# A change to a kernel

A Trainium2 kernel in raw Bass. Each change is traced through the code before it is run; then its result is given, and at the end why.

## The inputs

From the reference program:

~~~python
kernel_name = 'mk_recurrent_d2_jaxref_r8_9f4800'
~~~

The reference program's inputs, by name, type and shape:

~~~text
L0_attn_in_features: float32 [4, 1024, 128]
L0_attn_W_q: float32 [128, 128]
L0_attn_W_k: float32 [128, 128]
L0_attn_W_v: float32 [128, 128]
L0_attn_W_o: float32 [128, 128]
L0_ffn_W1: float32 [512, 128]
L0_ffn_b1: float32 [512]
L0_ffn_W2: float32 [128, 512]
L0_ffn_b2: float32 [128]
L0_ffn_scale: float32 []
L1_attn_Wq: float32 [128, 128]
L1_attn_Wk: float32 [128, 128]
L1_attn_Wv: float32 [128, 128]
L1_attn_Wg: float32 [128, 128]
L1_ffn_router_w: float32 [8, 128]
L1_ffn_router_b: float32 [8]
L1_ffn_fc1_w: float32 [8, 512, 128]
L1_ffn_fc1_b: float32 [8, 512]
L1_ffn_fc2_w: float32 [8, 128, 512]
L1_ffn_fc2_b: float32 [8, 128]
L1_ffn_layer_scale: float32 [8, 128]
~~~

## The kernel

This version passes the check below. Parts that the changes do not touch are left out, as marked.

~~~python
from contextlib import ExitStack
import numpy as np
import concourse.bass as bass
from concourse import mybir
F32 = mybir.dt.float32
BF16 = mybir.dt.bfloat16
I32 = mybir.dt.int32
ALU = mybir.AluOpType
ACT = mybir.ActivationFunctionType
AX = mybir.AxisListType
P = 128
B, S, D = 4, 1024, 128
H, DH = 16, 8
NT = S // P
NTILES = B * NT
HALF = 512
FF = 512
FC = FF // P
QUADS = H // 4
ROWS = 64
VW = 32
# ... lines 22 to 25 left out
Q_PARTS, K_PARTS = {"hi": 0, "mid": 1, "lo": 2}, {"hi": 2, "mid": 1, "lo": 0}
PAIRED = ((0, slice(0, 3 * DH), slice(0, 3 * DH)), (3 * DH, slice(0, 2 * DH), slice(DH, 3 * DH)),
          (5 * DH, slice(0, DH), slice(2 * DH, 3 * DH)))
NE = 8
# ... lines 30 to 32 left out
SLOTS = SLOT_TILES * P
ALL_SLOTS = NE * SLOTS
NO_SLOT = ALL_SLOTS
ROW = D + 2
BUFS = 3
# ... lines 38 to 40 left out
def linker(engine, semaphore, base):
    count = [0]
# ... lines 43 to 48 left out
class Space:
    def __init__(self, nc):
        self.nc, self.stack = nc, ExitStack()
    def __enter__(self):
        self.stack.__enter__()
        return self
    def __exit__(self, *e):
        return self.stack.__exit__(*e)
    def sb(self, name, shape, dt=F32):
        return self.stack.enter_context(self.nc.sbuf_tensor(name, shape, dt))
    def psum(self, name):
        return self.stack.enter_context(self.nc.psum_tensor(name, [P, 8, HALF], F32))
    def sem(self, name):
        return self.stack.enter_context(self.nc.semaphore(name))
class Groups:
    def __init__(self, m):
        self.q, self.k = m.sb("q_groups", [P, QUADS, 2, S], BF16), m.sb("k_groups", [P, QUADS, 2, S], BF16)
        self.zeroed = m.sem("groups_zeroed")
# ... lines 67 to 72 stand in the diff
    def clear(self, engine, t):
        engine.memset(t[:, :, :, :].rearrange("p s a f -> p (s a f)").bitcast(F32), 0.0).then_inc(self.zeroed, 1)
    def load_first(self, sp, A, b, s):
        for half in range(2):
# ... lines 77 to 80 left out
        for half in range(2):
# ... lines 82 to 86 left out
class SecondLayer:
    def __init__(self, m, kept_until):
        self.w_out, self.w_proj, self.w_vg = m.sb("w_outC", [P, D]), m.sb("w_projC", [P, 4, P]), m.sb("w_vgC", [P, 2, P])
        self.w_router, self.b_router = m.sb("w_routerC", [P, NE]), m.sb("b_routerC", [P, NE])
        self.ident, self.same_head = m.sb("identC", [P, P]), m.sb("same_headC", [P, P])
        self.tables = m.sb("tablesC", [P, 4, S])
        self.eps, self.power, self.warm = m.sb("epsC", [P, NT]), m.sb("powC", [P, NT]), m.sb("warmC", [P, NT])
# ... lines 94 to 100 stand in the diff
        self.x1, self.xn = m.sb("x1C", [P, NT, D]), m.sb("xnC", [P, NT, D])
        names = ("const init den_loaded rden_ready rden_stored in_loaded heads_loaded gated head_ready s_done x1_half x1_ready stats "
                 "moments var_ready rstd_ready xn_ready turned xnT_ready").split()
        self.sems = {"x1_stored": kept_until.x1_stored, **{n: m.sem(n + "C") for n in names}}
    def consts(self):
        return [(self.w_out, "w_outT"), (self.w_proj, "w_proj1"), (self.w_router, "w_routerT"), (self.w_vg, "w_vg1"),
                (self.tables, "tables1"), (self.same_head, "same_head")]
    def load_u(self, sp, A, b):
        sp.dma_start(self.u[:, :, :], A["u"][b + 1].rearrange("(t p) c -> p t c", p=P)).then_inc(self.sems["in_loaded"], 16)
    def load_x(self, sp, A, b):
        sp.dma_start(self.x[:, :, :], A["x"][b].rearrange("(t p) c -> p t c", p=P)).then_inc(self.sems["in_loaded"], 16)
    def load_heads(self, sp, A, b):
# ... lines 113 to 118 stand in the diff
        self.heads_stored, self.slots_cleared = [m.sem(f"out_storedB{c}") for c in range(2)], m.sem("slots_clearedB")
        self.second_stored, self.x1_stored = [m.sem(f"storedC{i}") for i in range(2)], m.sem("x1_storedC")
        self.inside_stored, self.diag_stored = ([m.sem(f"{n}_storedD{i}") for i in range(2)] for n in ("out", "diag"))
        self.sums_stored = [m.sem(f"sums_storedD{s}") for s in range(QUADS)]
    def wait_rows(self, engine):
        for i in range(2):
            engine.wait_ge(self.rows_stored[i], 16 * 15 * (B // 2))
# ... lines 126 to 137 stand in the diff
        for i in range(2):
            engine.wait_ge(self.inside_stored[i], 64 * B * QUADS // 2)
            engine.wait_ge(self.diag_stored[i], 16 * 2 * B * QUADS)
class TokenOrder:
    def __init__(self, m):
        self.causal, self.before, self.rank = m.sb("causalD", [P, P]), m.sb("beforeR", [P, P], BF16), m.sb("rankR", [P, NE])
        self.loaded = m.sem("constR")
# ... lines 145 to 147 left out
class ExpertBuffers:
    def __init__(self, m):
        self.ident = m.sb("identE", [P, P])
        self.x = m.sb("xE", [P, BUFS, SLOT_TILES, ROW])
        self.fc1, self.fc2 = m.sb("fc1E", [P, BUFS, FF]), m.sb("fc2E", [P, BUFS, FC, D])
        self.b1, self.b2, self.ls = m.sb("b1E", [P, BUFS, FC]), m.sb("b2E", [P, BUFS, D]), m.sb("lsE", [P, BUFS, D])
        self.x_in, self.w_in = ([m.sem(f"{n}E{i}") for i in range(BUFS)] for n in ("x_in", "w_in"))
    def load_ident(self, sp, A):
        sp.dma_start(self.ident[:, :], A["ident"]).then_inc(self.x_in[0], 16)
    def load_x(self, sp, A, e):
        sp.dma_start(self.x[:, e % BUFS], A["slot_x"][e * SLOTS:(e + 1) * SLOTS, :].rearrange("(t p) c -> p t c", p=P)
                     ).then_inc(self.x_in[e % BUFS], 16)
    def load_weights(self, sp, A, e):
        i = e % BUFS
        for dst, src in ((self.fc1[:, i, :], A["fc1T"][e]), (self.b1[:, i, :], A["fc1_b"][e]), (self.fc2[:, i], A["fc2T"][e]),
                         (self.b2[:, i, :], A["fc2_b"][e:e + 1].broadcast_to((P, D))),
                         (self.ls[:, i, :], A["ls"][e:e + 1].broadcast_to((P, D)))):
            sp.dma_start(dst, src).then_inc(self.w_in[i], 16)
# ... lines 166 to 173 left out
def project_and_ffn(nc, A, groups, kept_until):
    LOW, HIGH = slice(0, P // 2), slice(P // 2, P)
    with Space(nc) as m:
# ... lines 177 to 186 left out
        stat, mom, held = m.sb("statA", [P, NT, 6]), m.sb("momA", [P, NT, 2]), m.sb("heldA", [P, 1])
# ... lines 188 to 190 left out
        roped, rest = m.sb("ropedA", [P, 2, S]), m.sb("restA", [P, 2, S])
# ... lines 192 to 195 left out
        hi, mid, lo = (m.sb(n, [P, 2, 2, S], BF16) for n in ("hiA", "midA", "loA"))
        vaug = m.sb("vaugA", [P, 2, NT, H, VW])
        u = m.sb("uA", [P, 2, NT, D])
        loaded, ready = m.sem("constA"), m.sem("initA")
        x_loaded, stats, moments = m.sem("x_loadedA"), m.sem("statsA"), m.sem("momentsA")
# ... lines 201 to 205 left out
        hi_ready, rest_ready = m.sem("hi_readyA"), m.sem("rest_readyA")
        mid_ready, lo_ready = m.sem("mid_readyA"), m.sem("lo_readyA")
        h_done, gelu_done, u_done, u_ready = (m.sem(n) for n in ("h_doneA", "gelu_doneA", "u_doneA", "u_readyA"))
        stored, aug_stored = kept_until.rows_stored, m.sem("aug_storedA")
# ... lines 210 to 212 left out
        halves = [slice(half * HALF, half * HALF + HALF) for half in range(2)]
# ... lines 214 to 219 left out
                def store_parts(b, name, part):
                    for j, (layer, rows) in enumerate((("q0", Q_ROWS), ("k0", K_ROWS))):
                        for r in rows[name]:
                            sp.dma_start(A[layer][b, DH * r:DH * r + DH].rearrange("r h s -> (r h) s"),
                                         part[:, b % 2, j, :]).then_inc(stored[b % 2], 16)
# ... lines 225 to 480 left out
def attention(nc, A, groups, second, kept_until):
    NQ = B * QUADS
# ... lines 483 to 497 left out
    AHEAD, DELAY = 16, 4
    RING, BANKS = 4, 3
    LAG, DEEP = 5, 16
    def stream(x):
        first = [(x + 2, g) for g in range(AHEAD)]
        after = [(x + 1, g) for g in range(AHEAD, UNITS)] + first[:DELAY] + [(x + 1, None)] + first[DELAY:]
        return [u for u in after if u[0] < NQ]
    prologue = [(0, g) for g in range(AHEAD)] + stream(-1)
    order = prologue + [u for x in range(NQ) for u in stream(x)]
# ... lines 507 to 512 left out
    with Space(nc) as m:
        ps = m.psum("psB")
        mxb = [ps[:, i, :] for i in range(RING)]
        st = [ps[:, RING + i, :] for i in range(BANKS)]
        pv = ps[:, 7, :]
# ... lines 518 to 528 stand in the diff
        st_done, exp_done, pv_done = (m.sem(n) for n in ("st_doneB", "exp_doneB", "pv_doneB"))
        out_kept, out_stored = m.sem("out_keptB"), kept_until.heads_stored
# ... lines 531 to 534 left out
        halves = [slice(HALF * i, HALF * i + HALF) for i in range(2)]
        fours = [slice(4 * i, 4 * i + 4) for i in range(2)]
        half = [slice(ROWS * i, ROWS * i + ROWS) for i in range(2)]
        with nc.Block() as block:
            @block.sync
            def _(sp):
                def load(x):
# ... lines 542 to 544 left out
                    sp.dma_start(v[:, s, :, :], A["v0"][b].rearrange("p (t f) -> p t f", t=NT)[
                        :, :, s * 4 * VW:(s + 1) * 4 * VW]).then_inc(in_loaded[s], 16)
                def place(x):
                    for part in range(2):
# ... lines 549 to 559 stand in the diff
                    sp.dma_start(second.den[:, b, :], A["o0"][b, :, DH, :].rearrange("h (c i) -> h c i", i=P)
                                 ).then_inc(g2["den_loaded"], 16)
# ... lines 562 to 566 left out
                kept_until.wait_rows(sp)
# ... lines 568 to 572 left out
                for x in range(NQ):
# ... lines 574 to 585 left out
                    else:
# ... lines 587 to 592 left out
                        second.load_heads(sp, A, 1)
                        second.load_x(sp, A, 1)
# ... lines 595 to 601 stand in the diff
                        second.load_heads(sp, A, 0)
                    if x + QUADS < NQ:
                        sp.wait_ge(pv_done, SLOTS_B * (x + 1))
                        load(x + QUADS)
            @block.vector
            def _(dve):
                def reciprocals(b):
                    dve.wait_ge(g2["den_loaded"], 16 * (b + 1))
# ... lines 610 to 615 stand in the diff
                    if (x, g) == (SCALED, None):
# ... lines 617 to 643 left out
                x1, gate, xn, stat, mom, rstd = second.x1, second.gate, second.xn, second.stat, second.mom, second.rstd
# ... lines 645 to 665 left out
            def _(pool):
# ... lines 667 to 674 left out
                def split_maxima(x):
# ... lines 676 to 683 left out
                    nc.gpsimd.tensor_tensor(lower, lower, top[:, par, :], ALU.subtract).then_inc(split, 1)
# ... lines 685 to 696 left out
            def _(act):
                def keep(x, c):
# ... lines 699 to 705 stand in the diff
                nc.scalar.activation(second.warm[:, :], second.eps[:, :], ACT.Exp)
                for x in range(NQ):
                    for e, (j, heads) in enumerate(steps):
                        n = UNITS * x + e
                        w = slot_width(j) * len(heads)
                        if n >= DEEP:
                            act.wait_ge(pv_done, read_up_to(n - DEEP))
                        act.wait_ge(st_done, n + 1)
                        nc.scalar.activation(probs[:, n % DEEP, 0:w], st[n % BANKS][:, 0:w], ACT.Exp,
                                             scale=DH ** -0.5).then_inc(exp_done, 1)
# ... lines 716 to 725 left out
            def _(pe):
# ... lines 727 to 733 left out
                def for_maximum(x, g):
# ... lines 735 to 743 left out
                    def score(i):
                        hq = heads[i]
# ... lines 746 to 757 left out
                def for_products(x, e):
# ... lines 759 to 767 left out
                    def score(i):
                        hq = heads[i]
# ... lines 770 to 832 left out
                for x in range(NQ):
                    todo = stream(x)
                    pe.wait_ge(neg_placed[x % 2], PLACED * (x // 2 + 1))
                    for e, (j, heads) in enumerate(steps):
# ... lines 837 to 846 left out
                        if x == NQ - 1 and e == PROJECT_AT:
                            output_projection()
                        if x == NQ - 1 and e == TURN_AT:
                            turn_rows()
# ... lines 851 to 857 stand in the diff
        w_router, b_router, same_head = second.w_router, second.b_router, second.same_head
# ... lines 859 to 869 stand in the diff
        names = ("shift_ready projected vg_done v_kept g_kept router_done logits_ready terms_ready roped_ready hi_ready rest_ready mid_ready "
                 "lo_ready k_roped k_turned k_kept sum_done state_ready inter_done inter_kept").split()
        g = {**second.sems, **{n: m.sem(n + "C") for n in names}}
        stored = kept_until.second_stored
        STORES = SECOND_STORES
        LOADS = 16 * 2
        halves = [slice(half * HALF, half * HALF + HALF) for half in range(2)]
# ... lines 877 to 879 left out
        with nc.Block() as block:
# ... lines 881 to 886 stand in the diff
                sp.dma_start(A["rden"][B - 1].rearrange("h (c i) -> h c i", i=P), rden[:, B - 1, :]).then_inc(g["rden_stored"], 16)
                order.load(sp, A)
                def pair(it, last):
                    x1_out = [[as_held(A[n][bass.ds(it * 2 + i + 1, 1)]) for n in ("x1", "xn1")]
# ... lines 891 to 895 left out
                    k_rows = [{n: split_rows(A["k1"], it * 2 + i, r) for n, r in K_PARTS.items()} for i in range(2)]
                    count = [{n: in_register(sp, turn(it, i)(per, extra)) for n, per, extra in (
                        ("v_kept", 2, 2), ("x1_ready", 2, 4), ("g_kept", 2, 2),
                        ("xn_ready", NT, 2 * NT), ("hi_ready", 2, 2), ("mid_ready", 2, 2), ("lo_ready", 2, 2),
# ... lines 900 to 906 stand in the diff
                        for s in range(GROUPS_AHEAD):
                            groups.load_second(sp, A, 0, s)
# ... lines 909 to 912 left out
                    for i in range(2):
# ... lines 914 to 916 left out
                        sp.wait_ge(g["v_kept"], count[i]["v_kept"])
                        sp.dma_start(vd[i], v[:, i]).then_inc(stored[i], 16)
                        if not last:
                            sp.wait_ge(g["x1_ready"], count[i]["x1_ready"])
                            second.load_u(sp, A, b + 2)
                            second.load_x(sp, A, b + 2)
                        if not last or i == 0:
                            sp.wait_ge(g["xn_ready"], count[i]["xn_ready"])
                            sp.dma_start(x1_out[i][0], x1[:, :, :]).then_inc(g["x1_stored"], 16)
                            sp.dma_start(x1_out[i][1], xn[:, :, :]).then_inc(g["x1_stored"], 16)
                        sp.wait_ge(g["g_kept"], count[i]["g_kept"])
                        sp.dma_start(gd[i], gate1[:, i]).then_inc(stored[i], 16)
                        sp.wait_ge(g["hi_ready"], count[i]["hi_ready"])
# ... lines 930 to 939 stand in the diff
                    pair(it, False)
                pair(B // 2 - 1, True)
            @block.vector
            def _(dve):
                nc.vector.memset(state[:, 0, :], 0.0).then_inc(g["init"], 1)
                for i in range(2):
                    dve.sem_inc(stored[i], 1)
                dve.sem_inc(g["x1_stored"], 1)
                dve.sem_inc(g["logits_ready"], 1)
                def heads(at):
                    dve.wait_ge(g["heads_loaded"], at(LOADS, LOADS))
                    for half, c in enumerate(halves):
                        nc.vector.tensor_tensor(headT[:, c], oT[:, c], scale[:, c], ALU.mult).then_inc(g["head_ready"], 1)
# ... lines 953 to 971 left out
                def pair(it, last):
# ... lines 973 to 1005 left out
            def _(pool):
# ... lines 1007 to 1018 left out
                def pair(it, last):
                    for i in range(2):
                        at = turn(it, i)
                        def rope(half):
# ... lines 1023 to 1025 left out
                            for j, ready in ((1, "k_roped"), (0, "roped_ready")):
                                nc.gpsimd.tensor_tensor(roped[:, j, halves[half]], terms[:, half, 2 * j, :],
                                                        terms[:, half, 2 * j + 1, :], ALU.add).then_inc(g[ready], 1)
                        rope(0)
                        if not last or i == 0:
                            deviation(turn(it, i + 1))
                        rope(1)
# ... lines 1033 to 1044 stand in the diff
                pair(B // 2 - 1, True)
# ... lines 1046 to 1052 stand in the diff
                    nc.scalar.copy(xnT[:, i, halves[half]], ps[:, half, :]).then_inc(g["xnT_ready"], 1)
                def pair(it, last):
                    for i in range(2):
# ... lines 1056 to 1065 stand in the diff
                            nc.scalar.activation(gate[:, :, :], u[:, :, :], ACT.Silu).then_inc(g["gated"], 1)
                        act.wait_ge(stored[i], it * (16 * STORES) + 1)
                        for half, t4 in enumerate(fours):
# ... lines 1069 to 1181 left out
def routing(nc, A, m, counts, L, order):
    TK = 2 * NTILES
    before, rank, loaded = order.before, order.rank, order.loaded
# ... lines 1185 to 1191 left out
    first = m.sb("firstR", [P, 2, NTILES])
# ... lines 1193 to 1202 left out
    weight = m.sb("weightR", [P, 2, NTILES])
# ... lines 1204 to 1218 left out
    def choose(dve, counts_read, counts_at):
# ... lines 1220 to 1250 left out
        for kk in range(2):
# ... lines 1252 to 1328 left out
        ready()
# ... lines 1330 to 1338 stand in the diff
    COUNT_AT = 2 * SLOTS_D
    FIRST_SCATTER, SCATTERS = 3, 6
    wide = [(hq, t) for t in (7, 6, 5) for hq in range(4)]
# ... lines 1342 to 1346 left out
        half = (i + 1) % 2
# ... lines 1348 to 1351 left out
    with Space(nc) as m:
# ... lines 1353 to 1356 left out
        causal, loaded = order.causal, order.loaded
        ones = m.sb("onesD", [P, VW])
        q, k, in_loaded = groups.q, groups.k, groups.loaded
# ... lines 1360 to 1367 stand in the diff
        score_filled, score_read = m.sem("score_filledD"), m.sem("score_readD")
# ... lines 1369 to 1375 stand in the diff
        IN_BEFORE, IN = 16 * 5 * B, 16 * 4 * len(PAIRED)
        def diag_before(group):
            return 4 * (group // 2) - (1 if group % 2 == 0 else 0)
# ... lines 1379 to 1382 left out
        with nc.Block() as block:
            @block.sync
            def _(sp):
                def load_values(b):
                    sp.dma_start(v[:, b % 2, :, 0:D], A["v1"][b].rearrange("p (t c) -> p t c", c=D)).then_inc(v_loaded[b % 2], 16)
# ... lines 1388 to 1400 stand in the diff
                            expert.load_weights(sp, A, e)
                    if n == BANKS - 6:
                        sp.wait_ge(scattered, 16 * 2 * NT * B)
                        for e in range(BUFS):
# ... lines 1405 to 1423 stand in the diff
                        sp.wait_ge(po_done, 2 * n)
                        load_values(n // (4 * QUADS) + 1)
            @block.vector
            def _(dve):
# ... lines 1428 to 1454 left out
                for g in range(NQ):
                    b, s = divmod(g, QUADS)
                    if b:
                        dve.wait_ge(sums_stored[s], 16 * b)
# ... lines 1459 to 1470 left out
            @block.gpsimd
# ... lines 1472 to 1487 stand in the diff
                    scatter(i)
                pool.wait_ge(scattered, 16 * 2 * NT * B)
            @block.scalar
            def _(act):
                def add_wide(n, s, hq, t):
                    act.wait_ge(score_filled, n + 1)
                    src, unit = score[n % SCORE_RING][:, 0:P * t], 4 * (t - 1) + hq
                    nc.scalar.activation(src, src, ACT.Abs, accum_out=sums[:, s, unit:unit + 1]).then_inc(score_read, 1)
                def keep_counts(n):
                    act.wait_ge(score_filled, n + 1)
                    nc.scalar.copy(counts[:, :, :].rearrange("p b f -> p (b f)"), score[n % SCORE_RING]).then_inc(score_read, 1)
# ... lines 1499 to 1505 left out
                def keep_bank(n):
                    group = n // 4
# ... lines 1508 to 1533 left out
            def _(pe):
# ... lines 1535 to 1548 left out
                def piece_parts(n):
                    half, pair, units = pieces[n % PIECES]
                    return len(units) if units else 4
                def piece_part(n, s, i):
                    half, pair, units = pieces[n % PIECES]
# ... lines 1554 to 1558 left out
                    else:
                        hq, t = units[i]
# ... lines 1561 to 1580 left out
                def diagonal_sums(n):
                    group, pair = divmod(n - 1, 2)
                    if pair == 0:
                        g, later = divmod(group, 2)
# ... lines 1585 to 1594 left out
                for beat in range(AHEAD + 3 * BANKS + 2):
                    g, j = divmod(beat, SLOTS_D)
                    b, s = divmod(g, QUADS)
                    if g < NQ:
# ... lines 1599 to 1604 left out
                        hq, t = wide[j]
# ... lines 1606 to 1618 left out
                    if beat >= AHEAD:
                        bank, step = divmod(beat - AHEAD, 3)
                        if step == 0 and bank < BANKS:
                            inside(2 * bank)
# ... lines 1623 to 1629 stand in the diff
    GELUS = 2 * FC
    with Space(nc) as m:
# ... lines 1632 to 1637 left out
        to = m.sb("toE", [P, 2, SLOT_TILES], I32)
# ... lines 1639 to 1642 left out
        sums, diag = m.sb("sumsE", [P, 2, QUADS, U, 4]), m.sb("diagE", [P, 2, P])
        gate1 = m.sb("gate1E", [P, 2, NT, D])
        outT = m.sb("outTE", [P, S])
# ... lines 1646 to 1655 stand in the diff
        y_biased, y_scaled, shared_ready, z_ready = (m.sem(n) for n in ("y_biasedE", "y_scaledE", "shared_readyE", "z_readyE"))
# ... lines 1657 to 1662 left out
        moe_ready, silued, prod_ready, done, stored = (m.sem(n) for n in ("moe_readyE", "siluedE", "prod_readyE", "doneE", "storedE"))
        WEIGHTS, RETS, SENT, DEN_STEPS, RET_STEPS = 16 * 5, 16 * 5, 16 * SLOT_TILES, 4, 9
        with nc.Block() as block:
            @block.sync
            def _(sp):
# ... lines 1668 to 1674 left out
                def load_rows(b):
# ... lines 1676 to 1681 stand in the diff
                load_retention(1)
                for e in range(NE):
# ... lines 1684 to 1690 left out
                    if e == 4:
                        for b in range(B):
                            sp.dma_start(x1[:, b], A["x1"][b].rearrange("p (t c) -> p t c", c=D)).then_inc(x1_loaded, 16)
# ... lines 1694 to 1704 left out
            def _(pool):
                for e in range(NE):
                    for t in range(SLOT_TILES):
                        pool.wait_ge(z_ready, SLOT_TILES * e + t + 1)
                        pool.indirect_dma_start(A["back"], bass.IndirectOffsetOnAxis(ap=to[:, e % 2, t:t + 1], axis=0),
                                                z[:, e % 2, t, :], None, bounds_check=2 * N - 1,
                                                oob_is_err=False).then_inc(sent[e % 2], 16)
# ... lines 1712 to 1795 left out
            def _(dve):
# ... lines 1797 to 1880 left out
                def last_expert():
                    e = NE - 1
                    i, at, first = e % BUFS, e % 2, 2 * e
# ... lines 1884 to 1917 left out
                def result(b):
                    dve.wait_ge(gated_ready, b + 1)
                    for half, t4 in enumerate(fours):
                        dve.wait_ge(silued, 2 * b + half + 1)
                        V.tensor_tensor(rows[1][:, b, t4, :], gated[:, b, t4, :], gate[:, b % 2, t4, :], ALU.mult).then_inc(prod_ready, 1)
                    for half, t4 in enumerate(fours):
                        dve.wait_ge(prod_ready, 2 * b + half + 1)
                        V.tensor_tensor(res[:, b, t4, :], rows[1][:, b, t4, :], x1[:, b, t4, :], ALU.add).then_inc(done, 1)
# ... lines 1926 to 1931 left out
def program(nc, A):
# ... lines 1933 to 1945 stand in the diff
    i = np.arange(S, dtype=f)
    d = np.arange(DH)
    sign = np.where(d % 2 == 0, -1.0, 1.0)
    ang0 = np.minimum(i, 255)[:, None] * (10000.0 ** (-2.0 * (d // 2) / DH))[None, :]
    rows = lambda a: np.tile(a.T, (H, 1))
# ... lines 1951 to 1979 left out
def layouts(inp):
# ... lines 1981 to 1986 left out
    q1, k1, v1, g1 = (t["L1_attn_W" + n] for n in "qkvg")
# ... lines 1988 to 2011 left out
    A = {n: nc.dram_tensor(n, a.shape, mybir.dt.from_np(a.dtype), kind="ExternalInput").ap() for n, a in arrays.items()}
    for n, (shape, dt) in SCRATCH.items():
        A[n] = nc.dram_tensor(n, shape, dt).ap()
# ... lines 2015 to 2024 left out
~~~

## The check

Each version is built for the chip and then run in the instruction-level simulator with its race detector on. The run must end, and the outputs must be finite and agree with the reference within bounds. A version can fail by a data race, a semaphore race, a deadlock, NaN or inf, wrong values, a read of memory that it has not written, or a refusal by the build. The simulator fills memory that was never written with NaN and refuses most reads of bytes that still belong to an earlier tile. The race detector takes semaphore waits and drains, with what follows from them, as order. Queue order serves between TensorE's matmuls and transposes, except in the row-tile case below; on another engine it does not order a compute instruction's write after an earlier compute instruction's read, whatever the distance. It also counts as data races, when nothing orders them, two engines on one PSUM bank and 32-partition quadrant, reads included; two matmuls from different row tiles of one tiling mode into one bank and quadrant; and two Pool instructions in which different Q7 cores both read or both write the same 16 partitions, the cores being counted from each operand's start partition. A wait on an engine's compute instruction covers its earlier compute instructions. Most reads of SBUF or PSUM bytes last written under another tensor's name are refused, padding included.

## Change 1, to the kernel above

~~~diff
--- before.py
+++ after.py
@@ -67,6 +67,7 @@
         self.loaded = [m.sem(f"groups_loaded{s}") for s in range(QUADS)]
         self.masks = [m.sb(n, [P, 2, P], BF16) for n in ("chooseB", "hideB", "hide_laterB")]
         self.masks_loaded = m.sem("masks_loaded")
+        self.mx, self.mx2 = m.sb("mxB", [P, 2, 2, 2, NT]), m.sb("mx2B", [P, 2, 2, 2, NT // 2])
     def load_masks(self, sp, A):
         for t, name in zip(self.masks, ("choose", "hide", "hide_later")):
             sp.dma_start(t[:], A[name]).then_inc(self.masks_loaded, 16)
@@ -94,7 +95,7 @@
         self.den, self.rden = m.sb("denC", [P, B, P]), m.sb("rdenC", [P, B, P])
         self.oT, self.scale = m.sb("oTC", [P, S]), m.sb("scaleC", [P, S])
         self.x, self.u, self.gate = m.sb("xC", [P, NT, D]), m.sb("uC", [P, NT, D]), m.sb("gateC", [P, NT, D])
-        self.headT = m.sb("headTC", [P, S])
+        self.headT, self.last_out = m.sb("headTC", [P, S]), m.sb("last_outC", [P, HALF])
         self.stat, self.mom, self.held = m.sb("statC", [P, NT, 6]), m.sb("momC", [P, NT, 2]), m.sb("heldC", [P, 1])
         self.var, self.rstd = m.sb("varC", [P, NT]), m.sb("rstdC", [P, NT])
         self.xnT = m.sb("xnTC", [P, 2, S])
@@ -113,6 +114,28 @@
         for dst, src in ((self.oT, A["o0"][b, :, 0:DH, :]), (self.scale, A["rden"][b][:, None, :].broadcast_to((H, DH, S)))):
             sp.dma_start(dst[:, :], src).then_inc(self.sems["heads_loaded"], 16)
 HEAD_STORES, SECOND_STORES = 16 * 4, 6 + 3
+def store_heads(sp, A, x, c, held, stored):
+    b, s = divmod(x, QUADS)
+    for hq in range(4):
+        sp.dma_start(A["o0"][b, 4 * s + hq, :, c * HALF:(c + 1) * HALF], held[VW * hq:VW * hq + 2 * DH, :]).then_inc(stored[c], 16)
+class LastParts:
+    def __init__(self, m):
+        self.held = m.sb("last_parts", [P, 2 * 2 * NT * ROW])
+        self.rest = self.held[:, 0:2 * S].rearrange("p (j s) -> p j s", j=2)
+        self.mid, self.lo = (self.held[:, i * S:i * S + S].bitcast(BF16).rearrange("p (j s) -> p j s", j=2) for i in (2, 3))
+        self.ready, self.stored = m.sem("last_lo_ready"), m.sem("last_parts_stored")
+    def rows(self):
+        return [self.held[:, i * 2 * NT * ROW:(i + 1) * 2 * NT * ROW].rearrange("p (k t c) -> p k t c", k=2, t=NT) for i in range(2)]
+    def results(self):
+        return self.held[:, 0:B * NT * D].rearrange("p (b t c) -> p b t c", b=B, t=NT)
+    def form_lo(self, nc):
+        for j in range(2):
+            ins = nc.gpsimd.tensor_tensor(self.lo[:, j, :], self.rest[:, j, :], self.mid[:, j, :], ALU.subtract)
+        ins.then_inc(self.ready, 1)
+    def store(self, sp, A, name, part):
+        for layer, parts in (("q1", Q_PARTS), ("k1", K_PARTS)):
+            r, j = DH * parts[name], 0 if layer == "q1" else 1
+            sp.dma_start(A[layer][B - 1, :, r:r + DH, :], part[:, j, :]).then_inc(self.stored, 16)
 class KeptUntil:
     def __init__(self, m):
         self.rows_stored = [m.sem(f"storedA{i}") for i in range(2)]
@@ -126,12 +149,15 @@
     def wait_heads(self, engine):
         for c in range(2):
             engine.wait_ge(self.heads_stored[c], HEAD_STORES * B * QUADS)
+    def wait_heads_but_last(self, engine):
+        for c in range(2):
+            engine.wait_ge(self.heads_stored[c], HEAD_STORES * (B * QUADS - c))
     def wait_slots(self, engine):
         engine.wait_ge(self.slots_cleared, 16 * (NE + 2 * NTILES // 4))
     def wait_second(self, engine):
         engine.wait_ge(self.x1_stored, 32 * B + 1)
         for i in range(2):
-            engine.wait_ge(self.second_stored[i], 16 * SECOND_STORES * (B // 2) + 1)
+            engine.wait_ge(self.second_stored[i], 16 * (SECOND_STORES * (B // 2) - 4 * i) + 1)
     def wait_retention(self, engine):
         for s in range(QUADS):
             engine.wait_ge(self.sums_stored[s], 16 * B)
@@ -518,11 +544,11 @@
         ident, g2 = second.ident, second.sems
         choose, hide, hide_later = groups.masks
         q, k, in_loaded = groups.q, groups.k, groups.loaded
-        mx, mx2 = m.sb("mxB", [P, 2, 2, 2, NT]), m.sb("mx2B", [P, 2, 2, 2, NT // 2])
+        mx, mx2 = groups.mx, groups.mx2
         neg = m.sb("negB", [64, 2, P], BF16)
         parts, top = m.sb("partsB", [P, 2, 2, 32]), m.sb("topB", [P, 2, 32], BF16)
         empty = m.sb("emptyB", [P, SLOT_TILES, ROW])
-        out = m.sb("outB", [P, 2, HALF])
+        out = [m.sb("outB", [P, HALF]), second.last_out]
         v = m.sb("vB", [P, QUADS, NT, 4 * VW])
         probs = m.sb("probsB", [P, DEEP, HALF])
         loaded, emptied, slots_cleared = m.sem("constB"), m.sem("emptiedB"), kept_until.slots_cleared
@@ -549,11 +575,8 @@
                         sp.dma_start(q[AUG + part:AUG + part + ROWS + 1:ROWS, x % QUADS, :, :],
                                      neg[32 * part:32 * part + 32, x % 2, :]).then_inc(neg_placed[x % 2], 16)
                 def store(x, c):
-                    b, s = divmod(x, QUADS)
                     sp.wait_ge(out_kept, 2 * x + c + 1)
-                    for hq in range(4):
-                        sp.dma_start(A["o0"][b, 4 * s + hq, :, c * HALF:(c + 1) * HALF],
-                                     out[VW * hq:VW * hq + 2 * DH, c, :]).then_inc(out_stored[c], 16)
+                    store_heads(sp, A, x, c, out[c], out_stored)
                 def load_dens(b):
                     for c in range(2):
                         sp.wait_ge(out_stored[c], STORED * QUADS * (b + 1))
@@ -595,7 +618,8 @@
                         sp.wait_ge(g2["xn_ready"], NT)
                         for name, held in (("x1", second.x1), ("xn1", second.xn)):
                             sp.dma_start(A[name][0].rearrange("p (t c) -> p t c", c=D), held[:, :, :]).then_inc(g2["x1_stored"], 16)
-                    store(x, 1)
+                    if x + 1 < NQ:
+                        store(x, 1)
                     if x == SCALED:
                         sp.wait_ge(g2["rden_stored"], 16)
                         second.load_x(sp, A, 0)
@@ -610,6 +634,7 @@
                     nc.vector.reciprocal(second.rden[:, b, :], second.den[:, b, :]).then_inc(g2["rden_ready"], 1)
                 for n, (x, g) in enumerate(order):
                     if n == AHEAD:
+                        kept_until.wait_rows(dve)
                         nc.vector.memset(empty[:, :, 0:D + 1], 0.0).then_inc(emptied, 1)
                         nc.vector.memset(empty[:, :, D + 1], float(2 * N)).then_inc(emptied, 1)
                     par = x % 2
@@ -699,7 +724,7 @@
                     act.wait_ge(pv_done, SLOTS_B * x + (4 if c == 0 else SLOTS_B))
                     if x:
                         act.wait_ge(out_stored[c], STORED * x)
-                    nc.scalar.copy(out[:, c, :], pv).then_inc(out_kept, 1)
+                    nc.scalar.copy(out[c][:, :], pv).then_inc(out_kept, 1)
                 act.wait_ge(g2["in_loaded"], 16)
                 nc.scalar.activation(second.gate[:, :, :], second.u[:, :, :], ACT.Silu).then_inc(g2["gated"], 1)
                 act.wait_ge(g2["init"], 2)
@@ -851,7 +876,7 @@
                     assert not todo
                 for y in waiting:
                     products(*y)
-def between_layers(nc, A, groups, L, second, order, kept_until):
+def between_layers(nc, A, groups, L, second, order, kept_until, last_parts):
     with Space(nc) as m:
         ps = m.psum("psC")
         ident, tables, w_proj, w_vg, w_out = second.ident, second.tables, second.w_proj, second.w_vg, second.w_out
@@ -859,11 +884,12 @@
         eps, power, den, rden = second.eps, second.power, second.den, second.rden
         oT, scale, x, u, gate, headT, x1 = second.oT, second.scale, second.x, second.u, second.gate, second.headT, second.x1
         stat, mom, held, var, rstd, xn, xnT = (second.stat, second.mom, second.held, second.var, second.rstd, second.xn, second.xnT)
-        hi, mid, lo = (m.sb(n, [P, 2, 2, S], BF16) for n in ("hiC", "midC", "loC"))
+        hi = [m.sb(f"hiC{i}", [P, 2, S], BF16) for i in range(2)]
+        mid, lo = [m.sb("midC", [P, 2, S], BF16), last_parts.mid], [m.sb("loC", [P, 2, S], BF16), last_parts.lo]
         v, gate1 = m.sb("vC", [P, 2, NT, D]), m.sb("gate1C", [P, 2, NT, D])
         inter = m.sb("interC", [P, 2, S])
         terms = m.sb("termsC", [P, 2, 4, HALF])
-        roped, rest = m.sb("ropedC", [P, 2, S]), m.sb("restC", [P, 2, S])
+        roped, rest = m.sb("ropedC", [P, 2, S]), last_parts.rest
         k_tok = m.sb("k_tokC", [P, NT, P])
         state = m.sb("stateC", [P, NT, P])
         shift = m.sb("shiftC", [P, NT])
@@ -881,6 +907,7 @@
             @block.sync
             def _(sp):
                 as_held = lambda ap: ap.rearrange("a p (t c) -> p (a t) c", c=D)
+                store_heads(sp, A, B * QUADS - 1, 1, second.last_out, kept_until.heads_stored)
                 kept_until.wait_heads(sp)
                 sp.dma_start(den[:, B - 1, :], A["o0"][B - 1, :, DH, :].rearrange("h (c i) -> h c i", i=P)).then_inc(g["den_loaded"], 16)
                 sp.wait_ge(g["rden_ready"], B)
@@ -900,7 +927,7 @@
                         ("inter_kept", 2, 3))} for i in range(2)]
                     def store_parts(i, name, part):
                         for j, rows in ((0, q_rows[i]), (1, k_rows[i])):
-                            sp.dma_start(rows[name], part[:, i, j, :]).then_inc(stored[i], 16)
+                            sp.dma_start(rows[name], part[i][:, j, :]).then_inc(stored[i], 16)
                     if last:
                         sp.wait_ge(stored[0], 16 * STORES + 1)
                         sp.wait_ge(groups.zeroed, 4)
@@ -930,10 +957,11 @@
                         store_parts(i, "hi", hi)
                         if b + 3 < B:
                             load_heads(b + 3)
-                        sp.wait_ge(g["mid_ready"], count[i]["mid_ready"])
-                        store_parts(i, "mid", mid)
-                        sp.wait_ge(g["lo_ready"], count[i]["lo_ready"])
-                        store_parts(i, "lo", lo)
+                        if not last or i == 0:
+                            sp.wait_ge(g["mid_ready"], count[i]["mid_ready"])
+                            store_parts(i, "mid", mid)
+                            sp.wait_ge(g["lo_ready"], count[i]["lo_ready"])
+                            store_parts(i, "lo", lo)
                         sp.wait_ge(g["inter_kept"], count[i]["inter_kept"])
                         sp.dma_start(nd[i], inter[:, i, :]).then_inc(stored[i], 16)
                 for it in range(B // 2 - 1):
@@ -1033,12 +1061,12 @@
                         for half, c in enumerate(halves):
                             pool.wait_ge(g["hi_ready"], at(2, half + 1))
                             for j in range(2):
-                                ins = nc.gpsimd.tensor_tensor(rest[:, j, c], roped[:, j, c], hi[:, i, j, c], ALU.subtract)
+                                ins = nc.gpsimd.tensor_tensor(rest[:, j, c], roped[:, j, c], hi[i][:, j, c], ALU.subtract)
                             ins.then_inc(g["rest_ready"], 1)
-                        for half, c in enumerate(halves):
+                        for half, c in enumerate(halves if not last or i == 0 else ()):
                             pool.wait_ge(g["mid_ready"], at(2, half + 1))
                             for j in range(2):
-                                ins = nc.gpsimd.tensor_tensor(lo[:, i, j, c], rest[:, j, c], mid[:, i, j, c], ALU.subtract)
+                                ins = nc.gpsimd.tensor_tensor(lo[i][:, j, c], rest[:, j, c], mid[i][:, j, c], ALU.subtract)
                             ins.then_inc(g["lo_ready"], 1)
                 for it in range(B // 2 - 1):
                     pair(it, False)
@@ -1046,7 +1074,7 @@
             @block.scalar
             def _(act):
                 act.sem_inc(g["inter_kept"], 1)
-                kept_until.wait_heads(act)
+                kept_until.wait_heads_but_last(act)
                 kept_until.wait_slots(act)
                 def columns(at, i, half):
                     act.wait_ge(g["turned"], at(2, half + 1))
@@ -1056,10 +1084,10 @@
                         at, ahead = turn(it, i), turn(it, i + 1)
                         def first_part(half):
                             act.wait_ge(g["roped_ready"], at(2, half + 3))
-                            nc.scalar.copy(hi[:, i, :, halves[half]], roped[:, :, halves[half]]).then_inc(g["hi_ready"], 1)
+                            nc.scalar.copy(hi[i][:, :, halves[half]], roped[:, :, halves[half]]).then_inc(g["hi_ready"], 1)
                         def second_part(half):
                             act.wait_ge(g["rest_ready"], at(2, half + 1))
-                            nc.scalar.copy(mid[:, i, :, halves[half]], rest[:, :, halves[half]]).then_inc(g["mid_ready"], 1)
+                            nc.scalar.copy(mid[i][:, :, halves[half]], rest[:, :, halves[half]]).then_inc(g["mid_ready"], 1)
                         if not last or i == 0:
                             act.wait_ge(g["in_loaded"], ahead(LOADS, LOADS))
                             act.wait_ge(g["x1_half"], at(2, 2))
@@ -1330,9 +1358,28 @@
         V.tensor_tensor(flat2[3], flat2[2], keep[:, :], ALU.mult).then_inc(routed, 1)
         yield
     return exponentials, count_tokens, choose, index, weight, routed
-def retention(nc, A, groups, L, order, expert, kept_until):
+BANKS_KEPT = 8
+class LastBanks:
+    def __init__(self, m):
+        self.out, self.sums = m.sb("outD", [P, BANKS_KEPT, HALF]), m.sb("sumsD", [P, QUADS, 4 * (NT - 1)])
+    def store_inside(self, sp, A, g, stored):
+        b, s, first = g // QUADS, g % QUADS, 4 * (g % 2)
+        for hq in range(4):
+            sp.dma_start(A["o1"][b, 4 * s + hq].rearrange("r (j i) -> r j i", j=4),
+                         self.out[VW * hq:VW * hq + DH, first:first + 4, 0:2 * P]).then_inc(stored[g % 2], 16)
+    def store_diagonal(self, sp, A, n, stored):
+        group, pair = divmod(n - 1, 2)
+        b, s, c = group // (2 * QUADS), group // 2 % QUADS, group % 2
+        sp.dma_start(A["diag"][b, s, 4 * c:4 * c + 4, 2 * P * pair:2 * P * pair + 2 * P],
+                     self.out[0:P:VW, n % BANKS_KEPT, 2 * P:4 * P]).then_inc(stored[n // 4 % 2], 16)
+    def store_sums(self, sp, A, g, stored):
+        b, s = divmod(g, QUADS)
+        sp.dma_start(A["sums"][b, s], self.sums[:, s, :]).then_inc(stored[s], 16)
+    def rows(self):
+        return self.out[:, :, :].rearrange("p n f -> p (n f)").rearrange("p (b t c) -> p b t c", b=B, t=NT)
+def retention(nc, A, groups, L, order, expert, kept_until, last_parts, last_banks):
     SLOTS_D, PIECES = 12, 18
-    SCORE_RING, PIECE_RING, DEEP, DEEP_ABS, BANKS_KEPT = 2, 3, 8, 12, 8
+    SCORE_RING, PIECE_RING, DEEP, DEEP_ABS = 2, 3, 8, 12
     NQ = B * QUADS
     BANKS = NT * NQ // 2
     AHEAD = 4
@@ -1360,8 +1407,8 @@
         v = m.sb("vD", [P, 2, NT, D + VW - DH])
         kept = m.sb("keptD", [P, DEEP, 4 * P])
         counts = m.sb("countsD", [P, 2, HALF])
-        x, token = m.sb("xD", [P, B, 2, NT, ROW]), m.sb("tokenD", [P, B, 2 * NT])
-        out = m.sb("outD", [P, BANKS_KEPT, HALF])
+        x, token = [m.sb(f"xD{b}", [P, 2, NT, ROW]) for b in range(2)] + last_parts.rows(), m.sb("tokenD", [P, B, 2 * NT])
+        out, sums = last_banks.out, last_banks.sums
         absd = m.sb("absD", [P, DEEP_ABS, 4 * P])
         exponentials, count_tokens, choose, index, weight, routed = routing(nc, A, m, counts, L, order)
         cleared, v_loaded = m.sem("clearedD"), [m.sem(f"v_loadedD{i}") for i in range(2)]
@@ -1369,7 +1416,6 @@
         piece_filled, piece_read = m.sem("piece_filledD"), m.sem("piece_readD")
         po_done = m.sem("po_doneD")
         abs_dve, abs_act = m.sem("abs_dveD"), m.sem("abs_actD")
-        sums = m.sb("sumsD", [P, QUADS, 4 * (NT - 1)])
         bank_done, bank_kept = m.sem("bank_doneD"), m.sem("bank_keptD")
         out_stored, diag_stored, sums_stored = kept_until.inside_stored, kept_until.diag_stored, kept_until.sums_stored
         x_loaded, scatter_step, scattered = m.sem("x_loadedD"), m.sem("scatter_stepD"), m.sem("scatteredD")
@@ -1388,13 +1434,18 @@
                 load_values(0)
                 for s in range(GROUPS_AHEAD, QUADS):
                     groups.load_second(sp, A, 0, s)
+                last_parts.store(sp, A, "mid", last_parts.mid)
                 kept_until.wait_second(sp)
                 load_values(1)
                 sp.dma_start(token[:, :, :], A["token"].rearrange("b p k -> p b k")).then_inc(x_loaded, 16)
                 for b in range(B):
+                    if b == 2:
+                        sp.wait_ge(last_parts.ready, 1)
+                        last_parts.store(sp, A, "lo", last_parts.lo)
+                        sp.wait_ge(last_parts.stored, 64)
                     for kk in range(2):
-                        sp.dma_start(x[:, b, kk, :, 0:D], A["xn1"][b].rearrange("p (t c) -> p t c", c=D)).then_inc(x_loaded, 16)
-                for n in range(BANKS + 1):
+                        sp.dma_start(x[b][:, kk, :, 0:D], A["xn1"][b].rearrange("p (t c) -> p t c", c=D)).then_inc(x_loaded, 16)
+                for n in range(BANKS):
                     if n == BANKS - 8:
                         expert.load_ident(sp, A)
                         for e in range(BUFS):
@@ -1405,19 +1456,14 @@
                             expert.load_x(sp, A, e)
                     sp.wait_ge(bank_kept, n + 1)
                     if n:
-                        group, pair = divmod(n - 1, 2)
-                        b, s, c = group // (2 * QUADS), group // 2 % QUADS, group % 2
-                        sp.dma_start(A["diag"][b, s, 4 * c:4 * c + 4, 2 * P * pair:2 * P * pair + 2 * P],
-                                     out[0:P:VW, n % BANKS_KEPT, 2 * P:4 * P]).then_inc(diag_stored[n // 4 % 2], 16)
-                    if n % 4 == 3:
+                        last_banks.store_diagonal(sp, A, n, diag_stored)
+                    if n % 4 == 3 and n + 1 < BANKS:
                         g = n // 4
-                        b, s, first = g // QUADS, g % QUADS, 4 * (g % 2)
-                        for hq in range(4):
-                            sp.dma_start(A["o1"][b, 4 * s + hq].rearrange("r (j i) -> r j i", j=4),
-                                         out[VW * hq:VW * hq + DH, first:first + 4, 0:2 * P]).then_inc(out_stored[g % 2], 16)
+                        b, s = divmod(g, QUADS)
+                        last_banks.store_inside(sp, A, g, out_stored)
                         sp.wait_ge(score_read, scores_before(SLOTS_D * (g + 1)))
                         sp.wait_ge(piece_read, PIECES * (g + 1))
-                        sp.dma_start(A["sums"][b, s], sums[:, s, :]).then_inc(sums_stored[s], 16)
+                        last_banks.store_sums(sp, A, g, sums_stored)
                         if b + 1 < B:
                             groups.load_second(sp, A, b + 1, s)
                     if n % (4 * QUADS) == 0 and n and n // (4 * QUADS) + 1 < B:
@@ -1472,16 +1518,18 @@
             def _(pool):
                 nc.gpsimd.memset(v[:, :, :, D:], 0.0).then_inc(cleared, 1)
                 nc.gpsimd.memset(ones[:, :], 1.0).then_inc(cleared, 1)
+                last_parts.form_lo(nc)
                 def label_rows():
                     pool.wait_ge(x_loaded, 16 * (1 + 2 * B))
                     pool.wait_ge(routed, 2)
-                    nc.gpsimd.tensor_copy(x[:, :, :, :, D], weight[:, :, :].rearrange("p k (b t) -> p b k t", b=B)).then_inc(scatter_step, 1)
-                    nc.gpsimd.tensor_copy(x[:, :, :, :, D + 1], token[:, :, :].rearrange("p b (k t) -> p b k t", k=2)).then_inc(scatter_step, 1)
-                    pool.wait_ge(scatter_step, 2)
+                    for b in range(B):
+                        nc.gpsimd.tensor_copy(x[b][:, :, :, D], weight[:, :, NT * b:NT * b + NT]).then_inc(scatter_step, 1)
+                        nc.gpsimd.tensor_copy(x[b][:, :, :, D + 1], token[:, b, :].rearrange("p (k t) -> p k t", k=2)).then_inc(scatter_step, 1)
+                    pool.wait_ge(scatter_step, 2 * B)
                 def scatter(i):
                     b, kk, t = i // (2 * NT), i // NT % 2, i % NT
                     pool.indirect_dma_start(A["slot_x"], bass.IndirectOffsetOnAxis(ap=index[:, kk, NT * b + t:NT * b + t + 1], axis=0),
-                                            x[:, b, kk, t, :], None, bounds_check=ALL_SLOTS - 1, oob_is_err=False).then_inc(scattered, 16)
+                                            x[b][:, kk, t, :], None, bounds_check=ALL_SLOTS - 1, oob_is_err=False).then_inc(scattered, 16)
                 label_rows()
                 for i in range(2 * NT * B):
                     pool.wait_ge(piece_read, PIECES * FIRST_SCATTER + PIECES // SCATTERS * i + 1)
@@ -1623,7 +1671,7 @@
                             inside(2 * bank + 1)
                         if step == 1 and bank:
                             diagonal_sums(bank)
-def experts_and_finish(nc, A, groups, expert, kept_until):
+def experts_and_finish(nc, A, groups, expert, kept_until, last_parts, last_banks):
     PART = SLOTS // 2
     U = NT - 1
     RING = 3
@@ -1646,10 +1694,10 @@
         den, rden = m.sb("denE", [P, NT, H]), m.sb("rdenE", [P, NT, H])
         ret, sq, normed = (m.sb(n, [P, NT, D]) for n in ("retE", "sqE", "normedE"))
         ms, root, rms, square = (m.sb(n, [P, NT * H]) for n in ("msE", "rootE", "rmsE", "squareE"))
-        gated, x1 = m.sb("gatedE", [P, B, NT, D]), m.sb("x1E", [P, B, NT, D])
+        gated, x1 = m.sb("gatedE", [P, B, NT, D]), last_banks.rows()
         rows = [t[:, :, :, :].rearrange("p s a f -> p (s a f)").bitcast(F32).rearrange("p (b t c) -> p b t c", b=B, t=NT)
                 for t in (groups.q, groups.k)]
-        gate, res = m.sb("gateE", [P, 2, NT, D]), m.sb("resE", [P, B, NT, D])
+        gate, res = m.sb("gateE", [P, 2, NT, D]), last_parts.results()
         x1_loaded = m.sem("x1_loadedE")
         side_in = [m.sem(f"side_inE{i}") for i in range(2)]
         turned, xT_ready, h_done, gelu_done, y_done = (m.sem(n) for n in ("turnedE", "xT_readyE", "h_doneE", "gelu_doneE", "y_doneE"))
@@ -1676,6 +1724,9 @@
                     for kk in range(2):
                         back = A["back"][kk * N + b * S:kk * N + (b + 1) * S, :]
                         sp.dma_start(rows[kk][:, b], back.rearrange("(p t) c -> p t c", p=P)).then_inc(rows_in[b], 16)
+                last_banks.store_inside(sp, A, B * QUADS - 1, kept_until.inside_stored)
+                last_banks.store_sums(sp, A, B * QUADS - 1, kept_until.sums_stored)
+                last_banks.store_diagonal(sp, A, B * QUADS * NT // 2, kept_until.diag_stored)
                 load_retention(0, slice(0, 4))
                 kept_until.wait_retention(sp)
                 load_retention(0, slice(4, 5))
@@ -1933,13 +1984,15 @@
     with Space(nc) as m:
         groups, order, logits, kept_until = Groups(m), TokenOrder(m), m.sb("logits", [P, NTILES, NE]), KeptUntil(m)
         project_and_ffn(nc, A, groups, kept_until)
-        with Space(nc) as n:
-            second = SecondLayer(n, kept_until)
-            attention(nc, A, groups, second, kept_until)
-            between_layers(nc, A, groups, logits, second, order, kept_until)
-        expert = ExpertBuffers(m)
-        retention(nc, A, groups, logits, order, expert, kept_until)
-        experts_and_finish(nc, A, groups, expert, kept_until)
+        with Space(nc) as later:
+            last_parts = LastParts(later)
+            with Space(nc) as n:
+                second = SecondLayer(n, kept_until)
+                attention(nc, A, groups, second, kept_until)
+                between_layers(nc, A, groups, logits, second, order, kept_until, last_parts)
+            expert, last_banks = ExpertBuffers(later), LastBanks(later)
+            retention(nc, A, groups, logits, order, expert, kept_until, last_parts, last_banks)
+            experts_and_finish(nc, A, groups, expert, kept_until, last_parts, last_banks)
 def constants():
     bf16 = mybir.dt.np(BF16)
     f = np.float64
~~~

### Trace

1. The diff, hunk by hunk.
- `Groups` gains `mx` and `mx2` (256 + 128 bytes a partition).
- `SecondLayer` gains `last_out` (2048 bytes).
- New: `store_heads`, and `LastParts` with one tensor of 4160 floats plus semaphores `ready` and `stored`.
- `wait_heads_but_last` is new; `wait_second` asks for less on index 1.
- Attention: `out` becomes two tensors; the store of (15, 1) is dropped; DVE gains `wait_rows`.
- Between layers: that store is issued; `hi`, `mid`, `lo` are split; `rest` and index 1 of `mid` and `lo` lie in `LastParts`; batch 3 loses its lo arithmetic and its mid and lo stores.
- Retention: `LastBanks` holds `out` and `sums`; `x` is four pieces; mid and lo are stored here; the final bank stores move to the expert phase.
- Experts: `x1` and `res` alias kept tensors. `program` nests the spaces.

2. Layout of `LastParts.held`. `rest` is floats 0..2047. `mid` is 2048..3071 and `lo` 3072..4095, each viewed as 2048 bf16. `rows()` gives 0..2079 and 2080..4159 (2·8·130 = 2080 each). `results()` takes 4·8·128 = 4096. All fit in 4160, and all are one tensor name, so the rule on another tensor's bytes does not apply.

3. Attention, `mx`. DVE writes it in the first 16 units, before the new wait. It now lies in `Groups`, below every phase's space, so no stage-A store reads those bytes.

4. Attention, `empty`. It moves up by 16640 + 2048 − 384 bytes. Might stage A's row stores still be reading there? `kept_until.wait_rows(dve)` stands directly before the two memsets, with 16·15·2 on each semaphore. Those DMAs were issued a phase earlier, so it cannot hang.

5. Other early writes that moved: `eps` and `power` go from about 21 KB to 37.7 KB above stage A's base; their writer is left out. The DMA sources `hi`, `mid`, `lo`, `vaug`, `u` span at least 64 KiB. The old unguarded `empty` lay near 68 KB, and `roped` and `rest` (16 KiB) precede them, so the sources start above that. 37.7 KB is below them. `load_u` reads DRAM `u`, a product of the same row stores.

6. The last head store. Formerly `store(15, 1)` waited `out_kept` ≥ 32. Now ACT's copy ends in the attention block, and the store is the next block's first SP instruction. The phases already hand compute results across block ends with no semaphore (`second.rden` for instance), the kept semaphores covering DMAs only. `last_out` is in `SecondLayer`, so between-layer tiles do not cover it. `wait_heads(sp)` then asks 64·16 before `den` is read.

7. Does ACT's 64·15 on `heads_stored[1]` race with the new increments? Stores 0..14 give 960. ACT's `keep(15, 1)` already waited `out_stored[c]` ≥ 64·15, so 960 was reached before the last store was issued. Only the earlier increments meet the wait.

8. What covers `outB`? With `empty` at most about 4 KB, `outB` lies within the first 7.4 KB of the space, under `hiC0` or `hiC1`. ACT writes them after its own waits, index 0 at the full 1024.

9. Between layers, counts. Stores per batch: hi, mid, lo 2 each, and v, gate, inter: 9. Index 1 over two trips: 18 − 4 = 14, and `wait_second` has 9·2 − 4·1. SP drops the mid and lo waits and Pool the lo loop under the same condition. ACT still writes batch 3's mid. Pool's `lo[1]` of batch 1 is read by a store; ACT waits `stored[1]` ≥ 145 in the last trip before work that Pool waits on, so the later `form_lo` is behind that store.

10. Retention start. `form_lo` reads `rest` (Pool) and `mid` (ACT) of the earlier block and writes `lo`; both instructions start at partition 0, so cores keep their own partitions. SP stores mid (32), loads x[0], x[1], waits `ready` ≥ 1, stores lo (32), waits 64, then loads x[2] over `rest` and `mid`. Both readers are finished: Pool by `ready`, the DMAs by 64. Pool reaches `form_lo` after two memsets, so no cycle. `load_second` for batch 3 comes after the 64 as well.

11. The DRAM rows: `A[layer][B-1, :, r:r+DH, :]` is [16, 8, 1024] against [128, 1024], the form of `load_heads`. `split_rows` is left out, but q uses `Q_PARTS` and k uses `K_PARTS` as the old path does for k.

12. `label_rows`: 8 copies, wait 2·B = 8. `weight[:, :, 8b:8b+8]` is [P, 2, 8], matching `x[b][:, :, :, D]`; the token view is [P, 2, 8]. Each piece starts at partition 0.

13. Retention addresses. `load_values(0)` precedes `wait_second`. With `PART` ≤ 512 for one bank, SLOT_TILES is at most 8. At that bound, base 36512 + 16640 + experts 28400 + banks 16832 + `ones` puts `v` at about 98.5..108.2 KB, and a smaller SLOT_TILES puts it lower. Old sources near it: `last_out` (done by `wait_heads`), `x1C` at about 113.5 KB. No overlap with `x1C`. `kept`, next above `v`, now does lie over `x1C` and `xnC`, whose stores may be in flight. Its writer's first waits are left out. The old `absd`, written by both DVE and ACT, lay over `interC`, whose last store is the latest of all, so those engines needed such an order already. Not proved by printed lines.

14. Final banks. The loop covers 0..63. Diagonal stores 1..63 plus n = 64 in the expert phase: index 0 gets 3 + 28 + 1 = 32, times 16 = 512; index 1 gets 512. Inside: group 15 adds the eighth on index 1, 512. Sums: 64 for s = 3. All equal `wait_retention`. The tensors are in `later`, so `load_retention(0, slice(0, 4))` writes elsewhere.

15. `x1` over `outD`: 8·512 = 4096 = 4·8·128. It is loaded at e == 4, after SP passed `wait_retention`. `res` over `held`: scatters ended by Pool's wait on `scattered`.

16. Space. Between layers: −16384 + 16640 + 2048 + 384 = +2688; the printed parts reach about 195 KB of 213 KB. Experts grow by about 1.1 KB. The full totals cannot be formed.

17. Weighing: no fault is found. The riskiest new access is `x[2]` over `rest` and `mid`, closed by `sp.wait_ge(last_parts.stored, 64)` after `last_parts.ready`. What remains is the shifted `kept` and unseen space totals. A pass is the forecast, with a data race as the likeliest alternative.

Verdict before the run: it passes the check (chance of passing: 80 in 100).

### Result

The version passed the check.

## Why change 1 passed

A near version failed with a data race:

~~~text
RaceCondition: Single-core race (core 0)
WRITE(emptyB) without proper synchronization with prior op READ(hiA) that updates storedA0 to 304, but this WRITE only waited on storedA0 >= 240. The prior op is SDMA packets on HWDGE queue of SP (qSPDynamicHW) engines 0,1,2,3,4,5,6,7,8,9,10,11,12,13,14,15 (#66 on engine 0).
Prior Instruction I-139 :  SP DMACopy out=[dt.bfloat16@q0_set+1900544:[[1024, 128], [1, 1024]]] in=[dt.bfloat16@hiA_set:[[4096, 128], [1, 1024]]] queue=qSPDynamicHW mode=Copy oob_is_err=True cce_op=AluOpType.bypass single_packet=False ant_dge_precooked=True  update:S[storedA0]+=16
[cut]
~~~

From that version to this one:

~~~diff
--- before.py
+++ after.py
@@ -635,4 +635,5 @@
                 for n, (x, g) in enumerate(order):
                     if n == AHEAD:
+                        kept_until.wait_rows(dve)
                         nc.vector.memset(empty[:, :, 0:D + 1], 0.0).then_inc(emptied, 1)
                         nc.vector.memset(empty[:, :, D + 1], float(2 * N)).then_inc(emptied, 1)
~~~

The riskiest place is `empty`. `LastParts` (16640 bytes) and `last_out` (2048) go in below it, and `mx` and `mx2` (384) move out, so `emptyB` starts 18304 bytes higher relative to stage A's buffers. Stage A's parts were kept there, and their stores to DRAM may still be reading. The first memsets come early, at `n == AHEAD`.

The added `kept_until.wait_rows(dve)` waits on DVE for 16·15·2 = 480 on both row semaphores. The near version differs only in that line. Its message names the pair: the write to `emptyB` against an SP DMA's read of `hiA`. That DMA takes `storedA0` to 304, and the write had waited for only 240 = 16·15, one batch's stores. 480 covers 304. `kept_until.wait_rows(sp)` orders SP, and another engine only through what that engine waits for.

Before the change `empty` lay 18304 bytes lower against those buffers, and the passing kernel had no such wait in the printed lines. Likely it lay clear of the sources.

The deciding rule, from the message and the check, is that a compute instruction that overwrites bytes an SP DMA reads needs a wait that covers that DMA. The Trainium skill supports the semaphore part: only the full count shows that a DMA has finished.

On a chip. No chip run of this version is shown, and a pass in the simulator leaves that open.

The trace in hindsight. The forecast was right. Step 4 decided it: it asked whether row stores still read the moved `empty`, and closed that with `kept_until.wait_rows(dve)`.

One aside in step 6 is false: "with no semaphore (`second.rden` for instance)". The printed store of `rden[:, B - 1, :]` follows `sp.wait_ge(g["rden_ready"], B)`. The handover of `last_out` over the block end therefore had no printed support there; the pass settles it for the checker.

Step 5 placed `hiA` only by inference. The message shows `hiA` meeting `emptyB`, which by the printed sizes starts about 86.4 KB above the stage's base, far over 37.7 KB. Steps 8 and 13 guessed SLOT_TILES, and step 13 left `kept` unproved; the pass settles both for the checker, as it does the unformed space totals in step 16.

To carry over. When kept tensors are added below a later phase's buffers, recompute which older DMA sources each shifted buffer now covers, and check that its first writer waits for the full count of those DMAs, on its own engine or through what it waits for.
